# A change to a kernel

A Trainium2 kernel in raw Bass. Each change is traced through the code before it is run; then its result is given, and at the end why.

## The inputs

From the reference program:

~~~python
kernel_name = 'mk_gnn_resnorm_d1_gnn_r32_d9e19a'
~~~

The reference program's inputs, by name, type and shape:

~~~text
x: float32 [3125, 128]
src: int32 [50000]
dst: int32 [50000]
L0_gnn_q1_w: float32 [128, 256]
L0_gnn_q1_b: float32 [256]
L0_gnn_k1_w: float32 [128, 256]
L0_gnn_k1_b: float32 [256]
L0_gnn_v1_w: float32 [128, 256]
L0_gnn_v1_b: float32 [256]
L0_gnn_s1_w: float32 [128, 128]
L0_gnn_s1_b: float32 [128]
L0_gnn_q2_w: float32 [128, 256]
L0_gnn_q2_b: float32 [256]
L0_gnn_k2_w: float32 [128, 256]
L0_gnn_k2_b: float32 [256]
L0_gnn_v2_w: float32 [128, 256]
L0_gnn_v2_b: float32 [256]
L0_gnn_s2_w: float32 [128, 128]
L0_gnn_s2_b: float32 [128]
L0_gnn_lin1_w: float32 [128, 128]
L0_gnn_lin1_b: float32 [128]
L0_gnn_lin2_w: float32 [128, 128]
L0_gnn_lin2_b: float32 [128]
~~~

## The kernel

This version passes the check below. Parts that the changes do not touch are left out, as marked.

~~~python
import concourse.bass as bass
import numpy as np
from concourse import mybir
from concourse.alu_op_type import AluOpType as ALU
from contextlib import ExitStack
P = 128
NODES, EDGES, F, HEADS = 3125, 50000, 128, 2
CHUNKS = -(-EDGES // P)
BINS = -(-NODES // P)
SLOTS = BINS * P
PAD_NODE = SLOTS - 1
FULL = EDGES // P
TAIL = EDGES - FULL * P
CT = -(-CHUNKS // P)
SIZES = (26, 36, 44) + 4 * (48,) + (44, 40, 34)
STARTS = tuple(int(n) for n in np.cumsum((0,) + SIZES))
# ... lines 17 to 22 stand in the diff
DVE_EVERY = 6
TAIL_SLOTS = 24
# ... lines 25 to 31 stand in the diff
T_AHEAD = 2
LATE_ROWS, LATE_DST, LATE_MASKS = 1, 6, 7
NGR = -(-BINS // G)
C1 = F + 1
CW = HEADS * C1
ROW_SETS = -(-NBLK // G)
BIG = 1e30
# ... lines 39 to 45 stand in the diff
    k = min(G, BINS - g * G)
    return g * G, k, k * P
def program(nc, A, out):
    f32, i32, bf16 = mybir.dt.float32, mybir.dt.int32, mybir.dt.bfloat16
    ACT = mybir.ActivationFunctionType
    AX = mybir.AxisListType.X
    x_d, src_d, dst_d = A["x"], A["src"], A["dst"]
    h_d = nc.dram_tensor("h_rows", (SLOTS, F), f32, kind="Internal").ap()
    dl_d = nc.dram_tensor("local_dst_rows", (STEPS, P), bf16, kind="Internal").ap()
    ctx = ExitStack()
    with ctx:
        def sb(name, shape, dt=f32):
            return ctx.enter_context(nc.sbuf_tensor(name, shape, dt))
        def sem(name):
            return ctx.enter_context(nc.semaphore(name))
        x_rows = sb("x_rows", [P, BINS, F])
        xT = sb("xT", [P, SLOTS])
        gathered = sb("gathered", [P, RING, C1])
        table = sb("table", [P, BINS, 3, CW], bf16)
        acc = sb("acc", [P, BINS, CW])
# ... lines 66 to 80 left out
        src_i = tmp([CT, P], i32)
        dst_i = tmp([CT, P], i32)
        src_f = tmp([CT, P])
        dst_f = tmp([CT, P])
        before = tmp([CT, STEPS])
        sel = tmp([CT, STEPS])
        step_f = tmp([STEPS])
        step128 = tmp([STEPS])
        ends = sb("ends", [P, CT, ENDS])
        table_f = table[:, :, :, :].rearrange("p t a c -> p t (a c)").bitcast(f32)
        tmp = lender(table_f[:, 0:MASK_TILE, :].rearrange("p t c -> p (t c)"))
        wq = tmp([2, HEADS * F])
        wk = tmp([2, HEADS * F])
        wqT = tmp([4, F])
        wkT = tmp([4, C1])
        wlin = tmp([2, F])
        bq_wide = tmp([P])
        qk_bias = tmp([2, CW])
        tmp = lender(table_f[:, MASK_TILE:BINS, :].rearrange("p t c -> p (t c)"))
# ... lines 100 to 107 left out
        skip = tmp([BINS, F])
        tmp = lender(table_f[:, MASK_TILE:BINS, :].rearrange("p t c -> p (t c)"))
        h_out = [tmp([G, F]) for _ in range(2)]
        tmp = lender(gathered[:, :, :].rearrange("p s c -> p (s c)"))
        u_n = [tmp([G * HEADS, C1]) for _ in range(2)]
        uT = [tmp([HEADS, G * P]) for _ in range(2)]
        den = tmp([NGR, G * HEADS])
        rden = tmp([NGR, G * HEADS])
        stats = tmp([BINS, 6])
        mv = tmp([BINS, 2])
        vare = tmp([BINS])
        std = tmp([BINS])
        rstd = tmp([BINS])
        shift = tmp([BINS])
        prev_i = sb("prev_i", [P, CT], i32)
        lastbin_i = sb("lastbin_i", [P, CT], i32)
        prevbin_i = sb("prevbin_i", [P, CT], i32)
        chunk_f = sb("chunk_f", [P, CT])
        chunk128 = sb("chunk128", [P, CT])
# ... lines 127 to 135 stand in the diff
        carry_b = sb("carry_b", [2, STEPS])
        seg_f = sb("seg_f", [BLK, NBLK, P], bf16)
        seg_b = sb("seg_b", [BLK, NBLK, P], bf16)
        in_last = sb("in_last", [BLK, NBLK, P], bf16)
        in_first = sb("in_first", [BLK, NBLK, P], bf16)
        first_hot = sb("first_hot", [P, NBLK])
        ident = sb("ident", [P, P])
        ones = sb("ones", [2, P])
        zeros = sb("zeros", [P, CW])
        col_f = sb("col_f", [P, P])
        col_b = sb("col_b", [P, P], bf16)
        ncol_b = sb("ncol_b", [P, P], bf16)
        part_f = sb("part_f", [P, 1])
        wv = sb("wv", [P, 2, HEADS * F])
        wskip = sb("wskip", [P, 2, F])
        bq = sb("bq", [P, 2, HEADS])
        bk = sb("bk", [P, 2, HEADS])
        bias_rows = sb("bias_rows", [BR, 2, G * F])
# ... lines 154 to 157 left out
        dl_bc = sb("dl_bc", [P, 2, BC * P], bf16)
        hot_t = sb("hot_t", [P, 2, BC, P], bf16)
        apart = sb("apart", [P, UN, P], bf16)
        whot = sb("whot", [P, UN, HEADS, P])
# ... lines 162 to 181 left out
        ps = ctx.enter_context(nc.psum_tensor("ps", [P, 8, 512], f32))
        bank_t = [ps[:, i, :] for i in (0, 1, 2)]
        bank_u = [ps[:, i, :] for i in (3, 4, 5)]
        bank_s, bank_r = ps[:, 6, :], ps[:, 7, :]
        bank_x = [ps[:, 0, :], ps[:, 1, :]]
        bank_h1 = ps[:, 2, :]
# ... lines 188 to 194 stand in the diff
        shrink_ready shrink_d_ready factor_mm off_ready off_tp below_ready scan_step acc_clear
        x_tp xT_ready un_ready node_step uT_tp uT0_ready uT1_ready projected rows_read h_tp hT_ready
        skip_mm skip_read
        t_mm part1 left_ready part2 part3 var_ready std_ready shift_ready y_ready y_out""".split()
        S = {n: sem(n) for n in SEMS}
        got = [sem(f"got{k}") for k in range(GQ)]
        h_saved = [sem(f"h_saved{k}") for k in range(2)]
        rows_out = [sem(f"rows_out{k}") for k in range(ROW_SETS)]
# ... lines 203 to 209 stand in the diff
        AHEAD = {"ACT": 2, "DVE": 3}
        SCAN_LINKS = 9
        def chain(eng, s, base=0):
            n = [0]
            def link_(ins):
                n[0] += 1
                ins.then_inc(s, 1)
                eng.wait_ge(s, base + n[0])
            link_.n = n
            return link_
        def rev(t):
# ... lines 221 to 229 stand in the diff
                j = next((j for j in range(NBLK) if 0 <= t - STARTS[j + 1] < S_SLOTS), None)
                k = max((j for j in range(NBLK) if STARTS[j + 1] + S_SLOTS <= t), default=None)
                n = 0
                if k is not None:
                    since, width = t - STARTS[k + 1] - S_SLOTS + 1, (SIZES + (TAIL_SLOTS,))[k + 1]
                    n = min(STARTS[k] + SIZES[k] * since // width, STARTS[k + 1]) - c
                yield (t if t < STEPS else None), ((j, t - STARTS[j + 1]) if j is not None else None), range(c, c + n)
# ... lines 237 to 241 left out
        for a, _, cs in slots():
            for c in cs:
                by_dve[c] = a is None or c % DVE_EVERY == 1
        def made(l, c, dve):
# ... lines 246 to 260 stand in the diff
                for t in range(1, CT):
                    n = min(P, CHUNKS - t * P)
                    sp.dma_start(prev_i[0:n, t:t + 1],
                                 lastcol[t * P - 1:t * P - 1 + n, :]).then_inc(S["edges_in"], 16)
            sp.dma_start(x_rows[:, 0:BINS - 1, :],
                         x_d[0:(BINS - 1) * P, :].rearrange("(t p) f -> p t f", p=P)).then_inc(S["x_in"], 16)
            sp.dma_start(x_rows[0:NODES - (BINS - 1) * P, BINS - 1, :],
                         x_d[(BINS - 1) * P:NODES, :]).then_inc(S["x_in"], 16)
            def store_rows(w):
                sp.wait_ge(S["rb_ready"], w + 1)
                for j in range(G * w, min(G * (w + 1), NBLK)):
                    sp.dma_start(dl_d[STARTS[j]:STARTS[j + 1], :], dl_rb[0:SIZES[j], j, :]).then_inc(rows_out[w], 16)
            store_rows(0)
            dl_flat = dl_d.rearrange("(o s) e -> o (s e)", o=1)
            per_layer = STEPS // BC
            for l in range(2):
                for q in range(per_layer):
# ... lines 278 to 281 left out
                    if n >= 2:
                        sp.wait_ge(S["hot_t_ready"], n - 1)
                    w = BLOCK_OF[(q + 1) * BC - 1] // G
                    if l == 0 and (q == 0 or w != BLOCK_OF[q * BC - 1] // G):
                        sp.wait_ge(rows_out[w], 16 * len(range(G * w, min(G * (w + 1), NBLK))))
                    sp.dma_start(dl_bc[:, n % 2, :],
                                 dl_flat[:, q * BC * P:(q + 1) * BC * P].to_broadcast([P, BC * P])
                                 ).then_inc(dl_in[n % 2], 16)
                if l == 0:
                    for g in range(NGR):
                        t0, k, _ = group(g)
                        sp.wait_ge(S["rows_read"], g + 1)
                        sp.dma_start(h_d.rearrange("(t p) f -> p t f", p=P)[:, t0:t0 + k, :],
                                     h_out[g % 2][:, 0:k, :]).then_inc(h_saved[g % 2], 16)
            for g in range(NGR):
                t0, k, _ = group(g)
                sp.wait_ge(S["y_ready"], g + 1)
                if t0 + k < BINS:
                    sp.dma_start(out[t0 * P:(t0 + k) * P, :].rearrange("(t p) f -> p t f", p=P),
                                 x_rows[:, t0:t0 + k, :]).then_inc(S["y_out"], 16)
                else:
                    assert k == 1
                    sp.dma_start(out[t0 * P:NODES, :], x_rows[0:NODES - t0 * P, t0, :]).then_inc(S["y_out"], 16)
# ... lines 305 to 352 stand in the diff
                        return A[f"L0_gnn_{NAMES[n][l]}_b"]
                    for n, t in enumerate((bq, bk)):
                        act.dma_start(t[:, l, :], bias(n).rearrange("(h k) -> k h", h=HEADS)).then_inc(S["weights_in"], 16)
                    for t in range(G):
                        act.dma_start(bias_rows[HEADS * t:HEADS * (t + 1), l, t * F:(t + 1) * F],
                                      bias(2).rearrange("(h k) -> h k", h=HEADS)).then_inc(S["weights_in"], 16)
                    for n in (3, 4):
                        act.dma_start(bias_rows[BR - 5 + n:BR - 4 + n, l, :].rearrange("o (t k) -> o t k", t=G),
                                      bias(n).rearrange("(o a k) -> o a k", o=1, a=1).to_broadcast([1, G, F])
                                      ).then_inc(S["weights_in"], 16)
            for m in range(4):
                act.wait_ge(S["weights_tp"], m + 1)
                nc.scalar.copy(wqT[:, m, :], bank_t[m % 2][:, 0:F])
                nc.scalar.copy(wkT[:, m, 0:F], bank_t[m % 2][:, F:2 * F]).then_inc(S["weights_tp_copied"], 1)
            def row_set(w):
                act.wait_ge(S["prep_copied"], w + 3)
# ... lines 369 to 371 left out
            for m in range(4):
                l, h = divmod(m, 2)
                act.wait_ge(S["qk_mm"], m + 1)
                nc.scalar.mul(qk[:, l, h * C1:(h + 1) * C1], bank_u[m % 2][:, 0:C1], F ** -0.5)
                nc.scalar.mul(qk_bias[:, l, h * C1:(h + 1) * C1], bank_u[m % 2][:, 256:256 + C1],
                              F ** -0.5).then_inc(S["qk_ready"], 1)
# ... lines 378 to 381 left out
            def split(l, k):
                n = l * BINS + k
                if k < BINS:
# ... lines 385 to 396 left out
            def scan(l, j, piece):
                s, r = l * NBLK + j, SIZES[j]
                if piece == 0:
                    act.wait_ge(S["row_tp"], s + 1)
                    nc.scalar.copy(a_row[0:r, :, :].rearrange("p h e -> p (h e)"),
                                   bank_s[0:r, 0:2 * P]).then_inc(S["row_ready"], 1)
# ... lines 403 to 406 left out
                if piece == 8:
                    act.wait_ge(S["off_tp"], s + 1)
                    nc.scalar.copy(below[:, j % 2, :, 0:r], bank_s[:, 256:256 + 2 * r].rearrange("p (h e) -> p h e", h=HEADS)
                                   ).then_inc(S["below_ready"], 1)
            def far_apart(l, c):
                if l * STEPS + c >= UN:
                    act.wait_ge(S["whot_ready"], l * STEPS + c - UN + 1)
                nc.scalar.activation(apart[:, c % UN, :], col_b[:, :], ACT.Square,
                                     bias=ndl_e[:, c:c + 1]).then_inc(S["apart_act"], 1)
            def weigh(l, c):
# ... lines 417 to 423 left out
                if n >= UN:
                    act.wait_ge(S["u_ready"], n - UN + 1)
                for h in range(HEADS):
                    o = c - STARTS[j]
                    last = nc.scalar.activation(whot[:, c % UN, h, :], apart[:, c % UN, :], ACT.Exp, scale=FAR,
                                                bias=below[:, j % 2, h, o:o + 1])
                last.then_inc(S["whot_ready"], 1)
            for l in range(2):
                for k in range(T_AHEAD + 1):
                    split(l, k)
                for t, (a, s, cs) in enumerate(slots()):
# ... lines 435 to 438 left out
                    if a is not None and a + T_AHEAD + 1 <= BINS:
                        split(l, a + T_AHEAD + 1)
                    k = None if a is None else a - LATE_MASKS - 2
                    if k is not None and 0 <= k < BINS:
# ... lines 443 to 445 left out
                    if s is not None:
# ... lines 447 to 452 left out
                for g in range(NGR + 3):
# ... lines 454 to 468 left out
                    if l == 1 and 2 <= g < NGR + 2:
                        t0, k, _ = group(g - 2)
                        act.wait_ge(S["var_ready"], g - 1)
                        nc.scalar.activation(std[:, t0:t0 + k], vare[:, t0:t0 + k], ACT.Sqrt).then_inc(S["std_ready"], 1)
                    if l == 1 and g >= 3:
                        t0, k, _ = group(g - 3)
                        act.wait_ge(S["shift_ready"], g - 2)
                        for t in range(t0, t0 + k):
                            last = nc.scalar.activation(x_rows[:, t, :], x_rows[:, t, :], ACT.Identity,
                                                        scale=rstd[:, t:t + 1], bias=shift[:, t:t + 1])
                        last.then_inc(S["y_ready"], 1)
# ... lines 480 to 492 stand in the diff
                else:
                    for j in range(G * (r - 2), min(G * (r - 1), NBLK)):
                        for t in range(CT):
                            last = nc.tensor.matmul(b[0:SIZES[j], (j % G) * P:(j % G + 1) * P],
                                                    sel[:, t, STARTS[j]:STARTS[j + 1]], dst_f[:, t, :],
                                                    start=(t == 0), stop=(t == CT - 1))
                last.then_inc(S["prep_mm"], 1)
            def x_tiles(g):
                t0, k, w = group(g)
                if g >= 2:
                    pe.wait_ge(S["xT_ready"], g - 1)
                for t in range(k):
# ... lines 505 to 512 stand in the diff
                if m >= 2:
                    pe.wait_ge(S["weights_tp_copied"], m - 1)
                nc.tensor.transpose(bank_t[m % 2][:, 0:F], wq[:, l, h * F:(h + 1) * F], ident[:, :])
                nc.tensor.transpose(bank_t[m % 2][:, F:2 * F], wk[:, l, h * F:(h + 1) * F],
                                    ident[:, :]).then_inc(S["weights_tp"], 1)
# ... lines 518 to 528 left out
            pe.wait_ge(S["x_in"], 32)
            for g in range(NGR):
                x_tiles(g)
            def late_prepare(a):
# ... lines 533 to 535 left out
                if a == LATE_DST - 1:
                    prepare(PREP - 1)
                if a == LATE_MASKS:
                    pe.wait_ge(S["prep_copied"], PREP)
                    nc.tensor.matmul(bank_r[:, 0:STEPS], ones[0:1, :], firsts[0:1], start=True, stop=True
                                     ).then_inc(S["first_mm"], 1)
            def make_t(l, k):
                n = l * BINS + k
# ... lines 544 to 556 left out
            def make_skip(l, g):
                t0, k, _ = group(g)
# ... lines 559 to 565 left out
            def step_t(l, t, b):
                n = l * STEPS + t
                if t % BC == 0:
                    pe.wait_ge(S["hot_t_ready"], n // BC + 1)
                if n >= NB:
                    pe.wait_ge(S["alpha_ready"], n - NB + 1)
                for part in range(3):
                    last = nc.tensor.matmul(bank_t[n % NB][:, 0:CW], hot_t[:, n // BC % 2, t % BC, :],
# ... lines 574 to 587 stand in the diff
                if piece == 0:
                    pe.wait_ge(S["alpha_ready"], l * STEPS + STARTS[j + 1])
                    for h in range(HEADS):
                        last = nc.tensor.transpose(bank_s[0:r, h * P:(h + 1) * P], alpha[:, j % 2, h, 0:r], ident[:, :])
                    last.then_inc(S["row_tp"], 1)
                if piece == 2:
                    pe.wait_ge(S["m_end_ready"], s + 1)
                    for n in range(2):
                        last = nc.tensor.transpose(bank_r[0:2, n * 64:n * 64 + r], m_end[0:r, 2 * n:2 * n + 2],
                                                   ident[0:r, 0:r])
                    last.then_inc(S["m_end_tp"], 1)
                if piece == 4:
                    pe.wait_ge(S["link_m_ready"], s + 1)
                    for n in range(2):
                        last = nc.tensor.transpose(bank_r[0:r, 256 + 2 * n:258 + 2 * n], link_m[:, n, 0:r],
                                                   ident[0:2, 0:2])
                    last.then_inc(S["link_tp"], 1)
                if piece == 6:
                    pe.wait_ge(S["shrink_d_ready"], s + 1)
                    nc.tensor.matmul(bank_r[:, 300:302], ones[:, :], shrink_d[:, :],
                                     start=True, stop=True).then_inc(S["factor_mm"], 1)
                if piece == 7:
                    pe.wait_ge(S["off_ready"], s + 1)
                    for h in range(HEADS):
                        last = nc.tensor.transpose(bank_s[:, 256 + h * r:256 + (h + 1) * r], a_off[0:r, h, :],
                                                   ident[0:r, 0:r])
                    last.then_inc(S["off_tp"], 1)
            for l in range(2):
                for k in range(T_AHEAD + 2):
                    make_t(l, k)
                b = {}
                for t, (a, s, cs) in enumerate(slots()):
                    if l == 0:
                        late_prepare(a)
                    if a is not None:
# ... lines 623 to 637 stand in the diff
                    if g < NGR:
                        t0, k, w = group(g)
                        m = l * NGR + g
                        if g == 0:
                            pe.wait_ge(S["skip_read"], (l + 1) * NGR)
# ... lines 643 to 646 left out
                        nc.tensor.transpose(bank_w[0:k * HEADS, g % 2 * P:(g % 2 + 1) * P],
                                            u_n[g % 2][:, 0:k * HEADS, F], ident[:, :])
                        for h in range(HEADS):
                            for t in range(k):
                                last = nc.tensor.transpose((bank_x[g % 2], bank_h1)[h][:, t * P:(t + 1) * P],
                                                           u_n[g % 2][:, t * HEADS + h, 0:F], ident[:, :])
                        last.then_inc(S["uT_tp"], 1)
                    if 1 <= g <= NGR:
# ... lines 655 to 663 left out
                        for t in range(k):
                            o = bank_p[q % 2][:, t * P:(t + 1) * P]
                            for h in range(HEADS):
                                last = nc.tensor.matmul(o, uT[q % 2][:, h, t * P:(t + 1) * P],
                                                        wv[:, l, h * F:(h + 1) * F], start=False,
                                                        stop=(t == k - 1 and h == HEADS - 1))
                        last.then_inc(S["projected"], 1)
                    if l == 0 and g >= 2:
# ... lines 672 to 676 left out
                        for t in range(k):
                            last = nc.tensor.transpose(bank_b[:, t * P:(t + 1) * P], h_out[q % 2][:, t, :], ident[:, :])
                        last.then_inc(S["h_tp"], 1)
        @block.vector
        def _(dve):
# ... lines 682 to 709 stand in the diff
            last.then_inc(S["sel_ready"], 1)
            V.tensor_copy(col_b[:, :], col_f[:, :])
            V.tensor_scalar(ncol_b[:, :], col_f[:, :], -1.0, None, ALU.mult)
            V.memset(ones[:, :], 1.0)
            V.memset(run_b[:, :], -BIG)
# ... lines 715 to 729 stand in the diff
                dve.wait_ge(S["prep_mm"], w + 3)
                for j in range(G * w, min(G * (w + 1), NBLK)):
                    last = V.tensor_scalar(dl_r[0:SIZES[j], j, :],
                                           banks[w % 2][0:SIZES[j], (j % G) * P:(j % G + 1) * P],
                                           part128[0:SIZES[j], 0:1], float(STARTS[j] * P), ALU.subtract, ALU.subtract)
                copied(2 + w, last)
# ... lines 736 to 740 left out
            V.tensor_tensor(wskip[:, :, :], wskip[:, :, :], wlin[:, :, :], ALU.add)
            dve.wait_ge(S["qk_ready"], 4)
            step(V.tensor_copy(bias3[0:65, :, :], qk_bias[0:65]))
            step(V.tensor_tensor(qk_bias[0:65], qk_bias[0:65], bias3[0:65, :, :], ALU.subtract))
            V.tensor_copy(bias3[32:33, :, :], qk_bias[32:33])
            step(V.tensor_copy(bias3[64:65, :, :], qk_bias[64:65]))
            step(V.tensor_tensor(qk_bias[64:65], qk_bias[64:65], bias3[64:65, :, :], ALU.subtract))
            V.tensor_copy(bias3[64:65, :, :], qk_bias[64:65]).then_inc(S["bias_ready"], 1)
            def split(l, k):
                n = l * BINS + k
                if k < BINS:
# ... lines 752 to 760 left out
            def penalty(o, i):
                return V.tensor_scalar(o, i, 1.0, BIG, ALU.subtract, ALU.mult)
            def masks():
                V.tensor_tensor(same[:, :, 0:P - 1], dl_r[:, :, 1:P], dl_r[:, :, 0:P - 1], ALU.is_equal)
                V.tensor_tensor(in_last[:, :, :], dl_r, dl_r[:, :, P - 1:P].to_broadcast([BLK, NBLK, P]), ALU.is_equal)
                V.tensor_tensor(in_first[:, :, :], dl_r, dl_r[:, :, 0:1].to_broadcast([BLK, NBLK, P]), ALU.is_equal)
                V.tensor_tensor(link[:, 1:STEPS], lasts[:, 0:STEPS - 1], firsts[:, 1:STEPS], ALU.is_equal)
                step(V.tensor_tensor(single, firsts, lasts, ALU.is_equal))
# ... lines 769 to 771 left out
                V.tensor_tensor(carry_f[:, :], link[:, 0:STEPS], single, ALU.mult)
                step(V.tensor_tensor(joined, link[:, 1:STEPS + 1], single, ALU.mult))
# ... lines 774 to 776 left out
                step(penalty(carry_b[:, :], rev(joined)))
            def first_hots():
                dve.wait_ge(S["first_mm"], 1)
                for j in range(NBLK):
                    last = V.tensor_scalar(first_hot[:, j:j + 1], bank_r[:, STARTS[j]:STARTS[j] + 1], part_f[:, 0:1], None,
                                           ALU.is_equal)
                last.then_inc(S["masks_ready"], 1)
            def late_prepare(a):
# ... lines 785 to 787 left out
                if a == LATE_DST:
                    dve.wait_ge(S["prep_mm"], PREP)
                    copied(PREP - 1, V.tensor_tensor(ndl_e[:, :], step128, banks[(PREP - 1) % 2][:, 0:STEPS],
                                                     ALU.subtract))
                if a == LATE_MASKS:
                    dve.wait_ge(S["prep_copied"], PREP)
                    masks()
                if a == LATE_MASKS + 1:
                    first_hots()
            def one_hot_t(q):
# ... lines 798 to 813 stand in the diff
                n = l * STEPS + c
                if n >= UN:
                    dve.wait_ge(S["whot_ready"], n - UN + 1)
                V.tensor_scalar(apart[:, c % UN, :], ncol_b[:, :], ndl_e[:, c:c + 1], None,
                                ALU.not_equal).then_inc(S["apart_dve"], 1)
            def read_skip(l, g):
# ... lines 820 to 824 left out
                else:
                    rows = x_rows[:, t0:t0 + k, :]
                    V.tensor_tensor(rows, rows, product, ALU.add).then_inc(S["skip_read"], 1)
            def step_add(l, c, b):
                n = l * STEPS + c
                if n >= 1:
                    dve.wait_ge(S["u_added"], n)
                dve.wait_ge(S["u_ready"], n + 1)
                bin_acc = acc[:, bass.ds(b, 1), :].rearrange("p o c -> p (o c)")
                V.tensor_tensor(bin_acc, bank_u[n % NB][:, 0:CW], bin_acc, ALU.add).then_inc(S["u_added"], 1)
            def scan(l, j, piece):
                s = l * NBLK + j
                ln = chain(dve, S["scan_step"], s * SCAN_LINKS + {1: 0, 3: 1, 5: 4, 6: 6, 7: 7}.get(piece, 0))
                p0, r = STARTS[j], SIZES[j]
                if piece == 1:
                    dve.wait_ge(S["row_ready"], s + 1)
                    for n, mask in enumerate((in_last, in_first)):
                        last = V.tensor_tensor(a_end[0:r, 2 * n:2 * n + 2, :], a_row[0:r, :, :],
                                               mask[0:r, j:j + 1, :].to_broadcast([r, HEADS, P]), ALU.add)
                    ln(last)
                    V.tensor_reduce(m_end[0:r, :], a_end[0:r, :, :], AX, ALU.max).then_inc(S["m_end_ready"], 1)
                if piece == 3:
                    dve.wait_ge(S["m_end_tp"], s + 1)
                    V.tensor_tensor_scan(run_f[:, 1:r + 1], carry_f[:, p0:p0 + r], bank_r[0:2, 0:r],
                                         run_f[:, 0:1], ALU.add, ALU.max)
                    ln(V.tensor_tensor_scan(rev(run_b[:, BLK - r:BLK]), carry_b[:, STEPS - p0 - r:STEPS - p0],
                                            rev(bank_r[0:2, 64:64 + r]),
                                            -BIG, ALU.add, ALU.max))
                    V.tensor_tensor(link_m[:, 0, 0:r], run_f[:, 0:r], linkneg[:, p0:p0 + r], ALU.add)
                    V.tensor_tensor(link_m[:, 1, 0:r], run_b[:, BLK - r + 1:BLK + 1], linkneg[:, p0 + 1:p0 + r + 1],
                                    ALU.add).then_inc(S["link_m_ready"], 1)
                    ln(V.scalar_tensor_tensor(out=drop[:, 0:1], in0=run_b[:, BLK - r:BLK - r + 1], scalar=run_f[:, 0:1],
                                              in1=run_f[:, 0:1], op0=ALU.max, op1=ALU.subtract))
                    V.tensor_tensor(drop[:, 1:2], drop[:, 0:1], link[:, p0:p0 + 1], ALU.mult).then_inc(S["drop_ready"], 1)
                    ln(V.tensor_copy(run_f[:, 0:1], run_f[:, r:r + 1]))
                if piece == 5:
                    dve.wait_ge(S["link_tp"], s + 1)
                    ln(V.tensor_copy(link_c[0:r, :], bank_r[0:r, 256:260]))
                    dve.wait_ge(S["shrink_ready"], s + 1)
                    V.tensor_scalar(shrink_d[:, :], ident[0:2, 0:2], shrink[:, 0:1], None,
                                    ALU.mult).then_inc(S["shrink_d_ready"], 1)
                    for h in range(HEADS):
                        V.tensor_tensor_scan(max_f[0:r, h, :], seg_f[0:r, j, :], a_row[0:r, h, :],
                                             link_c[0:r, h:h + 1], ALU.add, ALU.max)
                        last = V.tensor_tensor_scan(rev(max_b[0:r, h, :]), seg_b[0:r, j, :], rev(a_row[0:r, h, :]),
                                                    link_c[0:r, 2 + h:3 + h], ALU.add, ALU.max)
# ... lines 871 to 876 left out
                if piece == 7:
                    dve.wait_ge(S["factor_mm"], s + 1)
                    ln(V.tensor_scalar(shrink_1[:, :], bank_r[:, 300:302], 1.0, None, ALU.subtract))
                    V.tensor_scalar(factor[:, :], shrink_1[:, :], first_hot[:, j:j + 1], 1.0,
                                    ALU.mult, ALU.add).then_inc(S["scan_step"], 1)
            def rescale(l, j, b):
                s = l * NBLK + j
                dve.wait_ge(S["scan_step"], (s + 1) * SCAN_LINKS)
                if s > 0:
                    dve.wait_ge(S["u_added"], l * STEPS + STARTS[j])
                for h in range(HEADS):
                    o = acc[:, bass.ds(b, 1), h * C1:(h + 1) * C1].rearrange("p o c -> p (o c)")
                    last = V.tensor_scalar(o, o, factor[:, h:h + 1], None, ALU.mult)
                last.then_inc(S["ends_ready"], 1)
                dve.wait_ge(S["ends_ready"], s + 1)
            step(V.memset(run_f[:, 0:1], -BIG))
            for l in range(2):
                if l == 1:
                    step(V.memset(run_f[:, 0:1], -BIG))
# ... lines 896 to 898 left out
                q0 = l * (STEPS // BC)
                one_hot_t(q0)
                for t, (a, s, cs) in enumerate(slots()):
                    if l == 0:
                        late_prepare(a)
                    if a is not None:
                        if a + T_AHEAD + 1 <= BINS:
# ... lines 906 to 929 stand in the diff
                    t0, k, _ = group(g)
                    m = l * NGR + g
                    sums = acc[:, t0:t0 + k, :].rearrange("p t (h c) -> p (t h) c", h=HEADS)
                    d, r = den[:, g, 0:2 * k], rden[:, g, 0:2 * k]
# ... lines 934 to 936 left out
                    ln(V.tensor_scalar(d, sums[:, :, F], 1e-16, float(HEADS), ALU.add, ALU.mult))
                    ln(V.reciprocal(r, d))
                    V.tensor_tensor(u_n[g % 2][:, 0:2 * k, :], sums,
                                    r.rearrange("p (t o) -> p t o", o=1).to_broadcast([P, 2 * k, C1]),
                                    ALU.mult).then_inc(S["un_ready"], 1)
                normalise(0)
                for g in range(NGR + 3):
# ... lines 944 to 951 left out
                    if 2 <= g < NGR + 2:
# ... lines 953 to 955 left out
                        if l == 0:
# ... lines 957 to 959 left out
                            V.tensor_tensor(h_out[q % 2][:, 0:k, :], skip[:, t0:t0 + k, :],
                                            bank_p[q % 2][:, 0:w].rearrange("p (t f) -> p t f", t=k),
                                            ALU.add).then_inc(S["rows_read"], 1)
                        else:
                            rows = x_rows[:, t0:t0 + k, :]
                            V.tensor_tensor(rows, rows, bank_p[q % 2][:, 0:w].rearrange("p (t f) -> p t f", t=k),
                                            ALU.add).then_inc(S["rows_read"], 1)
# ... lines 967 to 969 left out
                            step(last)
                            for t in range(t0, t0 + k):
                                last = V.bn_aggr(mv[:, t, :], stats[:, t, :])
                            step(last)
                            V.tensor_scalar(vare[:, t0:t0 + k], mv[:, t0:t0 + k, 1], EPS_LN, None,
                                            ALU.add).then_inc(S["var_ready"], 1)
                    if l == 1 and g >= 3:
                        t0, k, _ = group(g - 3)
                        dve.wait_ge(S["std_ready"], g - 2)
                        step(V.reciprocal(rstd[:, t0:t0 + k], std[:, t0:t0 + k]))
                        V.scalar_tensor_tensor(out=shift[:, t0:t0 + k], in0=mv[:, t0:t0 + k, 0], scalar=-1.0,
                                               in1=rstd[:, t0:t0 + k], op0=ALU.mult, op1=ALU.mult
                                               ).then_inc(S["shift_ready"], 1)
_INS = ["x", "src", "dst"] + [f"L0_gnn_{n}_{k}" for n in ("q1", "k1", "v1", "s1", "q2", "k2", "v2", "s2", "lin1", "lin2")
# ... lines 984 to 999 left out
~~~

## The check

Each version is built for the chip and then run in the instruction-level simulator with its race detector on. The run must end, and the outputs must be finite and agree with the reference within bounds. A version can fail by a data race, a semaphore race, a deadlock, NaN or inf, wrong values, a read of memory that it has not written, or a refusal by the build. The simulator fills memory that was never written with NaN and refuses most reads of bytes that still belong to an earlier tile.

## Change 1, to the kernel above

~~~diff
--- before.py
+++ after.py
@@ -17,6 +17,7 @@
 NBLK, BLK, STEPS = len(SIZES), max(SIZES), STARTS[-1]
 RING = 98
 UN = 4
+RB = 8
 BC = 8
 GQ = 8
 S_SLOTS = 9
@@ -25,7 +26,7 @@
 NB = 3
 G = 4
 BR = G * HEADS + 2
-ENDS = 65
+ENDS = 97
 MASK_TILE = 12
 PE_AHEAD = 1
 SKIP_SLOT, SKIP_EVERY = 5, 3
@@ -39,7 +40,9 @@
 EPS_LN = 1e-5
 FAR = -1e4
 BLOCK_OF = tuple(j for j in range(NBLK) for _ in range(SIZES[j]))
-assert CHUNKS + BINS - 1 <= STEPS and STEPS % BC == 0
+assert CHUNKS + BINS - 1 <= STEPS and STEPS % BC == 0 and STEPS % RB == 0
+SPAN = BINS - 1
+assert RING > SPAN + max(SIZES) + S_SLOTS + 1 and CHUNKS < 4 * RING
 assert LATE_ROWS + 2 * (ROW_SETS - 1) < LATE_DST and LATE_MASKS + T_AHEAD + 2 <= MASK_TILE
 assert LATE_MASKS + 2 + BINS <= SIZES[0] + S_SLOTS
 def group(g):
@@ -127,9 +130,11 @@
         key = sb("key", [P, CT])
         keyprev = sb("keyprev", [P, CT])
         part128 = sb("part128", [P, 1])
-        src_e = sb("src_e", [P, STEPS], i32)
+        src_e = sb("src_e", [P, CT * P], i32)
+        ring_f = sb("ring_f", [P, 3, CT])
         ndl_e = sb("ndl_e", [P, STEPS])
         bin_i = sb("bin_i", [1, STEPS], i32)
+        slot_i = sb("slot_i", [1, STEPS], i32)
         link = sb("link", [2, STEPS + 1])
         linkneg = sb("linkneg", [2, STEPS + 1])
         carry_f = sb("carry_f", [2, STEPS])
@@ -188,7 +193,7 @@
         bank_p = [ps[:, 3, :], ps[:, 4, :]]
         bank_b = ps[:, 5, :]
         bank_w = ps[:, 7, :]
-        SEMS = """pads_set consts_set edges_in x_in weights_in dve_step ident_ready sel_ready prep_mm
+        SEMS = """src_pad pads_set frame_set consts_set src_in edges_in src_ready src_tp src_e_ready x_in weights_in dve_step ident_ready sel_ready prep_mm
         prep_copied rb_ready first_mm masks_ready ones_set weights_tp weights_tp_copied wk_bias
         bq_ready qk_mm qk_ready bias_ready hot_t_ready t_ready alpha_ready apart_act apart_dve whot_ready
         u_ready u_added row_tp row_ready ends_ready m_end_ready m_end_tp link_m_ready link_tp drop_ready
@@ -203,7 +208,7 @@
         dl_in = [sem(f"dl_in{k}") for k in range(2)]
         banks = [bank_s, bank_r]
         block = ctx.enter_context(nc.Block())
-        N_EDGE_DMA = 6 + CT
+        N_EDGE_DMA = 3 + CT
         N_WEIGHT_DMA = 2 * (5 + 2 + G + 2)
         PREP = 3 + ROW_SETS
         NAMES = [("q1", "q2"), ("k1", "k2"), ("v1", "v2"), ("s1", "s2"), ("lin1", "lin2")]
@@ -221,9 +226,16 @@
             return t[:, ::-1]
         def bins_of(etype, step):
             _, v = nc.values_load_multi_w_load_instructions(
-                bin_i[0:1, step:step + UN], engines=[etype], min_val=0, max_val=BINS - 1,
+                bin_i[0:1, step:step + RB], engines=[etype], min_val=0, max_val=BINS - 1,
                 skip_runtime_bounds_check_because="a step's bin is step - chunk, within 0..24 by the staircase")
             return v
+        def slots_of(etype, step):
+            _, v = nc.values_load_multi_w_load_instructions(
+                slot_i[0:1, step:step + RB], engines=[etype], min_val=0, max_val=RING - 1,
+                skip_runtime_bounds_check_because="a chunk's slot is its number modulo RING")
+            return v
+        def newest(t):
+            return min(t, CHUNKS - 1)
         def slots():
             t = c = 0
             while c < STEPS:
@@ -246,15 +258,16 @@
             return l * by_dve.count(dve) + by_dve[:c + 1].count(dve)
         @block.sync
         def _(sp):
-            sp.wait_ge(S["pads_set"], 4)
             three = (CT - 1) * P
-            for d, t in ((dst_d, dst_i), (src_d, src_i)):
+            for d, t, s, pads in ((src_d, src_i, S["src_in"], S["src_pad"]), (dst_d, dst_i, S["edges_in"], S["pads_set"])):
                 sp.dma_start(t[:, 0:CT - 1, :],
-                             d[0:three * P].rearrange("(t p e) -> p t e", p=P, e=P)).then_inc(S["edges_in"], 16)
+                             d[0:three * P].rearrange("(t p e) -> p t e", p=P, e=P)).then_inc(s, 16)
+                sp.wait_ge(pads, 1)
                 sp.dma_start(t[0:FULL - three, CT - 1, :],
-                             d[three * P:FULL * P].rearrange("(p e) -> p e", e=P)).then_inc(S["edges_in"], 16)
+                             d[three * P:FULL * P].rearrange("(p e) -> p e", e=P)).then_inc(s, 16)
                 sp.dma_start(t[FULL - three:FULL - three + 1, CT - 1, 0:TAIL],
-                             d[FULL * P:EDGES].rearrange("(p e) -> p e", p=1)).then_inc(S["edges_in"], 16)
+                             d[FULL * P:EDGES].rearrange("(p e) -> p e", p=1)).then_inc(s, 16)
+            sp.wait_ge(S["pads_set"], 3)
             with nc.allow_non_contiguous_dma(reason="one value of each chunk"):
                 lastcol = dst_d[0:FULL * P].rearrange("(c e) -> c e", e=P)[:, P - 1:P]
                 sp.dma_start(prev_i[1:P, 0:1], lastcol[0:P - 1, :]).then_inc(S["edges_in"], 16)
@@ -305,48 +318,49 @@
             sp.wait_ge(S["y_out"], 16 * NGR)
         @block.gpsimd
         def _(pool):
+            def iota(t, step, n, base_step):
+                return nc.gpsimd.iota(t, [[step, n]], base=0, channel_multiplier=base_step,
+                                      allow_small_or_imprecise_dtypes=True)
+            nc.gpsimd.memset(src_i[:, CT - 1, :], 0).then_inc(S["src_pad"], 1)
+            iota(col_f[:, :], 1, P, 0)
+            iota(part_f[:, :], 0, 1, 1).then_inc(S["frame_set"], 1)
             nc.gpsimd.memset(dst_i[:, CT - 1, :], PAD_NODE).then_inc(S["pads_set"], 1)
-            nc.gpsimd.memset(src_i[:, CT - 1, :], 0).then_inc(S["pads_set"], 1)
             nc.gpsimd.memset(prev_i[:, 0:1], 0)
             nc.gpsimd.memset(prev_i[:, 1:CT], PAD_NODE).then_inc(S["pads_set"], 1)
             nc.gpsimd.memset(x_rows[:, BINS - 1, :], 0.0).then_inc(S["pads_set"], 1)
             nc.gpsimd.memset(bias_rows[:, :, :], 0.0).then_inc(S["pads_set"], 1)
             nc.gpsimd.memset(ratio[:, :, :], 1.0)
             nc.gpsimd.memset(ends[:, :, :], 0.0)
-            def iota(t, step, n, base_step):
-                return nc.gpsimd.iota(t, [[step, n]], base=0, channel_multiplier=base_step,
-                                      allow_small_or_imprecise_dtypes=True)
             nc.gpsimd.memset(zeros[:, :], 0.0)
             iota(chunk_f[:, :], P, CT, 1)
             iota(chunk128[:, :], P * P, CT, P)
             iota(step_f, 1, STEPS, 0)
             iota(step128, P, STEPS, 0)
-            iota(part128[:, :], 0, 1, P)
-            iota(col_f[:, :], 1, P, 0)
-            iota(part_f[:, :], 0, 1, 1).then_inc(S["consts_set"], 1)
+            iota(part128[:, :], 0, 1, P).then_inc(S["consts_set"], 1)
             nc.gpsimd.memset(gathered[:, :, F:C1], 1.0).then_inc(S["ones_set"], 1)
-            pool.wait_ge(S["prep_copied"], 1)
             for l, rows in enumerate((x_d, h_d)):
                 if l == 1:
                     for k in range(2):
                         pool.wait_ge(h_saved[k], 16 * len(range(k, NGR, 2)))
                     nc.gpsimd.memset(gathered[:, :, F:C1], 1.0).then_inc(S["ones_set"], 1)
-                for t in range(STEPS):
-                    n = l * STEPS + t
-                    if t >= RING:
-                        pool.wait_ge(S["u_ready"], n - RING + 1)
+                for c in range(CHUNKS):
+                    n = l * CHUNKS + c
+                    if l == 0 and c % P == 0 and c <= P:
+                        pool.wait_ge(S["src_e_ready"], c // P + 1)
+                    if c >= RING:
+                        pool.wait_ge(S["u_ready"], l * STEPS + c - RING + SPAN + 1)
                     if n >= GQ:
                         pool.wait_ge(got[n % GQ], 16 * (n // GQ))
                     nc.gpsimd.indirect_dma_start(
-                        out=gathered[:, t % RING, 0:F], out_offset=None, in_=rows[:, :],
-                        in_offset=bass.IndirectOffsetOnAxis(ap=src_e[:, t:t + 1], axis=0),
+                        out=gathered[:, c % RING, 0:F], out_offset=None, in_=rows[:, :],
+                        in_offset=bass.IndirectOffsetOnAxis(ap=src_e[:, c:c + 1], axis=0),
                     ).then_inc(got[n % GQ], 16)
         @block.scalar
         def _(act):
             for l in range(2):
                 for n, t in enumerate((wq, wk, wv, wskip, wlin)):
                     act.dma_start(t[:, l, :], A[f"L0_gnn_{NAMES[n][l]}_w"][:, :]).then_inc(S["weights_in"], 16)
-            act.wait_ge(S["pads_set"], 5)
+            act.wait_ge(S["pads_set"], 4)
             with nc.allow_non_contiguous_dma(reason="biases as columns"):
                 for l in range(2):
                     def bias(n):
@@ -480,13 +494,19 @@
         @block.tensor
         def _(pe):
             PE = mybir.EngineType.PE
-            pe.wait_ge(S["sel_ready"], 1)
+            pe.wait_ge(S["ident_ready"], 1)
+            pe.wait_ge(S["src_ready"], 1)
+            nc.tensor.transpose(bank_t[0][:, 0:P], src_f[:, 0, :], ident[:, :]).then_inc(S["src_tp"], 1)
             def prepare(r):
                 if r >= 2:
                     pe.wait_ge(S["prep_copied"], r - 1)
                 b = banks[r % 2]
-                if r in (0, 1, PREP - 1):
-                    src = {0: src_f, 1: ends}.get(r, dst_f)
+                if r == 0:
+                    pe.wait_ge(S["src_ready"], 2)
+                    for t in range(1, CT):
+                        last = nc.tensor.transpose(b[:, t * P:(t + 1) * P], src_f[:, t, :], ident[:, :])
+                elif r in (1, PREP - 1):
+                    src = ends if r == 1 else dst_f
                     for t in range(CT):
                         last = nc.tensor.matmul(b[0:ENDS if r == 1 else P, 0:STEPS], src[:, t, :], sel[:, t, :],
                                                 start=(t == 0), stop=(t == CT - 1))
@@ -505,8 +525,9 @@
                     last = nc.tensor.transpose(bank_x[g % 2][:, t * P:(t + 1) * P], x_rows[:, t0 + t, :], ident[:, :])
                 last.then_inc(S["x_tp"], 1)
             prepare(0)
+            pe.wait_ge(S["sel_ready"], 1)
             prepare(1)
-            pe.wait_ge(S["ident_ready"], 1)
+            pe.wait_ge(S["src_e_ready"], 1)
             pe.wait_ge(S["weights_in"], 16 * N_WEIGHT_DMA)
             for m in range(4):
                 l, h = divmod(m, 2)
@@ -574,14 +595,15 @@
                                             table[:, bass.ds(b, 1), part, :].rearrange("p o c -> p (o c)"),
                                             start=(part == 0), stop=(part == 2))
                 last.then_inc(S["t_ready"], 1)
-            def step_u(l, c):
+            def step_u(l, c, slot):
                 n = l * STEPS + c
                 if n >= NB:
                     pe.wait_ge(S["u_added"], n - NB + 1)
                 pe.wait_ge(S["whot_ready"], n + 1)
                 for h in range(HEADS):
                     last = nc.tensor.matmul(bank_u[n % NB][:, h * C1:(h + 1) * C1], whot[:, c % UN, h, :],
-                                            gathered[:, c % RING, :], start=True, stop=True)
+                                            gathered[:, bass.ds(slot, 1), :].rearrange("p o c -> p (o c)"),
+                                            start=True, stop=True)
                 last.then_inc(S["u_ready"], 1)
             def scan(l, j, piece):
                 s, r = l * NBLK + j, SIZES[j]
@@ -623,15 +645,17 @@
                         if a + T_AHEAD + 2 < BINS:
                             make_t(l, a + T_AHEAD + 2)
                         for k in range(a + PE_AHEAD if a else 0, min(a + PE_AHEAD + 1, STEPS)):
-                            if k % UN == 0:
+                            if k % RB == 0:
                                 b = bins_of(PE, k)
                             if k < BINS:
                                 pe.wait_ge(S["part3"], l * BINS + k + 1)
-                            step_t(l, k, b[k % UN])
+                            step_t(l, k, b[k % RB])
                     if s is not None:
                         scan(l, *s)
                     for c in cs:
-                        step_u(l, c)
+                        if c % RB == 0:
+                            slot = slots_of(PE, c)
+                        step_u(l, c, slot[c % RB])
                     if skip_group(t, 0) is not None:
                         make_skip(l, skip_group(t, 0))
                 for g in range(NGR + 2):
@@ -682,28 +706,45 @@
             DVE = mybir.EngineType.DVE
             V = nc.vector
             step = chain(dve, S["dve_step"])
+            dve.wait_ge(S["frame_set"], 1)
+            V.tensor_scalar(ident[:, :], col_f[:, :], part_f[:, 0:1], None, ALU.is_equal).then_inc(S["ident_ready"], 1)
+            dve.wait_ge(S["src_in"], 16 * 3)
+            V.tensor_copy(src_f[:, 0, :], src_i[:, 0, :]).then_inc(S["src_ready"], 1)
+            V.tensor_copy(src_f[:, 1:CT, :], src_i[:, 1:CT, :]).then_inc(S["src_ready"], 1)
+            dve.wait_ge(S["src_tp"], 1)
+            V.tensor_copy(src_e[:, 0:P], bank_t[0][:, 0:P]).then_inc(S["src_e_ready"], 1)
+            def copied(r, ins):
+                ins.then_inc(S["prep_copied"], 1)
+            dve.wait_ge(S["prep_mm"], 1)
+            copied(0, V.tensor_copy(src_e[:, P:CT * P], bank_s[:, P:CT * P]))
             dve.wait_ge(S["consts_set"], 1)
             V.memset(dl_r, 0.0)
             step(V.memset(ones_b[:, :], 0.0))
             for k in (0, 32, 64):
                 V.memset(ones_b[k:k + 1, :], 1.0)
-            V.tensor_scalar(ident[:, :], col_f[:, :], part_f[:, 0:1], None, ALU.is_equal).then_inc(S["ident_ready"], 1)
             dve.wait_ge(S["edges_in"], 16 * N_EDGE_DMA)
             V.tensor_scalar(lastbin_i[:, :], dst_i[:, :, P - 1], 7, None, ALU.arith_shift_right)
             V.tensor_scalar(prevbin_i[:, :], prev_i[:, :], 7, None, ALU.arith_shift_right)
-            step(V.tensor_copy(src_f[:, :, :], src_i[:, :, :]))
+            step(V.tensor_scalar(ring_f[:, 0, :], chunk_f[:, :], float(CHUNKS - 1), None, ALU.min))
+            V.tensor_scalar(ring_f[:, 1, :], ring_f[:, 0, :], float(RING), None, ALU.is_ge)
             V.tensor_tensor(key[:, :], lastbin_i[:, :], chunk_f[:, :], ALU.add)
             V.scalar_tensor_tensor(out=keyprev[:, :], in0=prevbin_i[:, :], scalar=-1.0, in1=chunk_f[:, :],
                                    op0=ALU.add, op1=ALU.add)
             for t in range(CT):
                 last = V.tensor_scalar(dst_f[:, t, :], dst_i[:, t, :], chunk128[:, t:t + 1], None, ALU.add)
             step(last)
+            for m in (2, 3):
+                last = V.scalar_tensor_tensor(out=ring_f[:, 1 + m % 2, :], in0=ring_f[:, 0, :], scalar=float(m * RING),
+                                              in1=ring_f[:, 2 - m % 2, :], op0=ALU.is_ge, op1=ALU.add)
+                step(last)
             for t in range(CT):
                 last = V.tensor_scalar(before[:, t, :], step_f, key[:, t:t + 1], None, ALU.is_le)
             step(last)
             V.tensor_copy(ends[:, :, 0:2], dst_f[:, :, 0:1].to_broadcast([P, CT, 2]))
             V.tensor_copy(ends[:, :, 32:34], dst_f[:, :, P - 1:P].to_broadcast([P, CT, 2]))
             V.tensor_copy(ends[:, :, 64], chunk_f[:, :])
+            V.scalar_tensor_tensor(out=ends[:, :, 96], in0=ring_f[:, 2, :], scalar=-float(RING), in1=ring_f[:, 0, :],
+                                   op0=ALU.mult, op1=ALU.add)
             for t in range(CT):
                 last = V.scalar_tensor_tensor(out=sel[:, t, :], in0=step_f, scalar=keyprev[:, t:t + 1],
                                               in1=before[:, t, :], op0=ALU.is_gt, op1=ALU.mult)
@@ -715,15 +756,12 @@
             V.memset(link[:, :], 0.0)
             V.memset(seg_f[:, :, 0:1], 0.0)
             V.memset(seg_b[:, :, 0:1], 0.0)
-            def copied(r, ins):
-                ins.then_inc(S["prep_copied"], 1)
-            dve.wait_ge(S["prep_mm"], 1)
-            copied(0, V.tensor_copy(src_e[:, :], bank_s[:, 0:STEPS]))
             dve.wait_ge(S["weights_in"], 16 * N_WEIGHT_DMA)
             V.tensor_copy(wkT[:, :, F], bk[:, :, :].rearrange("p l h -> p (l h)")).then_inc(S["wk_bias"], 1)
             V.tensor_copy(bq_wide, bq[:, 0, 0:1].to_broadcast([P, P])).then_inc(S["bq_ready"], 1)
             dve.wait_ge(S["prep_mm"], 2)
             V.tensor_tensor(bin_i[:, :], step_f[0:1], bank_r[64:65, 0:STEPS], ALU.subtract)
+            V.tensor_copy(slot_i[:, :], bank_r[96:97, 0:STEPS])
             V.tensor_tensor(firsts, bank_r[0:2, 0:STEPS], step128[0:2], ALU.subtract)
             copied(1, V.tensor_tensor(lasts, bank_r[32:34, 0:STEPS], step128[0:2], ALU.subtract))
             def row_set(w):
@@ -798,16 +836,18 @@
                 dve.wait_ge(dl_in[q % 2], 16 * (q // 2 + 1))
                 V.tensor_scalar(hot_t[:, q % 2, :, :].rearrange("p k e -> p (k e)"), dl_bc[:, q % 2, :],
                                 part_f[:, 0:1], None, ALU.is_equal).then_inc(S["hot_t_ready"], 1)
-            def step_alpha(l, t):
+            def step_alpha(l, t, slot):
                 n, j = l * STEPS + t, BLOCK_OF[t]
+                m = l * CHUNKS + newest(t)
                 if n >= 2:
                     dve.wait_ge(S["alpha_ready"], n - 1)
-                dve.wait_ge(got[n % GQ], 16 * (n // GQ + 1))
+                if t == newest(t):
+                    dve.wait_ge(got[m % GQ], 16 * (m // GQ + 1))
                 dve.wait_ge(S["t_ready"], n + 1)
                 for h in range(HEADS):
                     last = V.scalar_tensor_tensor(
                         out=junk[:, t % 2, h, :], in0=bank_t[n % NB][:, h * C1:(h + 1) * C1], scalar=1.0,
-                        in1=gathered[:, t % RING, :], op0=ALU.mult, op1=ALU.mult,
+                        in1=gathered[:, bass.ds(slot, 1), :].rearrange("p o c -> p (o c)"), op0=ALU.mult, op1=ALU.mult,
                         accum_out=alpha[:, j % 2, h, t - STARTS[j]:t - STARTS[j] + 1])
                 last.then_inc(S["alpha_ready"], 1)
             def far_apart(l, c):
@@ -906,24 +946,26 @@
                             split(l, a + T_AHEAD + 1)
                         if a % BC == 1 and a // BC + 1 < STEPS // BC:
                             one_hot_t(q0 + a // BC + 1)
-                        step_alpha(l, a)
+                        if a % RB == 0:
+                            slot = slots_of(DVE, a)
+                        step_alpha(l, a, slot[a % RB])
                     if s is not None:
                         scan(l, *s)
                     for c in cs:
                         if c == 0:
                             dve.wait_ge(S["acc_clear"], (l + 1) * BINS)
                         else:
-                            step_add(l, c - 1, b[(c - 1) % UN])
+                            step_add(l, c - 1, b[(c - 1) % RB])
                         for k in range(c + AHEAD["DVE"] if c else 0, min(c + AHEAD["DVE"] + 1, STEPS)):
                             if by_dve[k]:
                                 far_apart(l, k)
-                        if c % UN == 0:
+                        if c % RB == 0:
                             b = bins_of(DVE, c)
                         if c in STARTS:
-                            rescale(l, BLOCK_OF[c], b[c % UN])
+                            rescale(l, BLOCK_OF[c], b[c % RB])
                     if skip_group(t, 1) is not None:
                         read_skip(l, skip_group(t, 1))
-                step_add(l, STEPS - 1, b[UN - 1])
+                step_add(l, STEPS - 1, b[RB - 1])
                 dve.wait_ge(S["u_added"], (l + 1) * STEPS)
                 dve.wait_ge(S["skip_read"], (l + 1) * NGR)
                 def normalise(g):
~~~

### Trace

1. Hunks in order.
- RB = 8 is added; ENDS goes from 65 to 97; new asserts and SPAN.
- src_e widens to [P, 512]; ring_f [P, 3, CT] and slot_i [1, STEPS] are added.
- Semaphores src_pad, frame_set, src_in, src_ready, src_tp and src_e_ready are added; N_EDGE_DMA becomes 3 + CT.
- bins_of loads RB values; slots_of and newest are new.
- SP reorders the edge loads, src first, on src_in.
- Pool reorders its memsets and iotas; the gathers run over chunks instead of steps.
- PE transposes src_f into bank_t[0] and bank_s; step_u indexes the ring by a register.
- DVE builds ident and src_e early, computes ring_f, fills ends[:, :, 96], copies slot_i, and indexes gathered by register in step_alpha.

2. Constants. CHUNKS = 391, BINS = 25, FULL = 390, TAIL = 80, CT = 4, STEPS = 416. STEPS % 8 = 0. RING 98 > 24 + 48 + 9 + 1 = 82, and 391 < 392. The asserts hold. SBUF growth is 384 + 48 + 1664 + 512 bytes, about 2.6 KiB per partition; the total cannot be formed, since allocations are left out.

3. Are the SP waits right? src_in gets three increments of 16, and DVE waits for 48. The first src DMA touches tiles 0 to 2 and needs no pad; the second follows `sp.wait_ge(pads, 1)` on src_pad, raised by the src_i memset. For dst, pads_set 1 is the dst_i memset, 2 is prev_i, 3 is x_rows, 4 is bias_rows. SP waits for 3 before prev_i and x_rows; ACT waits for 4 before the biases. edges_in counts 3 for dst, 1 for prev_i column 0, then t = 1..3: 7 = 3 + CT. These close.

4. Is the early transpose ordered? ident is written after frame_set, and PE waits on ident_ready and src_ready 1. The transpose fills bank_t[0][:, 0:128]; DVE waits on src_tp before reading it. prepare(0) waits for src_ready 2 and fills bank_s columns 128 to 511, inside one 2 KiB bank. DVE reads after prep_mm 1. The weight transposes reuse bank_t[0] only after `pe.wait_ge(S["src_e_ready"], 1)`, so the DVE read has finished. Closed.

5. Who raises src_e_ready for the gathers? Pool has `if l == 0 and c % P == 0 and c <= P: pool.wait_ge(S["src_e_ready"], c // P + 1)`. At c = 0 it needs 1; at c = 128 it needs 2. DVE gives 1 by the copy into src_e[:, 0:P]. The second copy is `copied(0, V.tensor_copy(src_e[:, P:CT * P], bank_s[:, P:CT * P]))`, and copied does only `ins.then_inc(S["prep_copied"], 1)`. The name is new in this diff, so no unchanged line that is left out can increment it. It stops at 1. Pool therefore waits for ever at chunk 128, and step_alpha at t = 128 waits for got of chunk 128. If the run gets that far, it hangs.

6. The ring slot arithmetic, on DVE, comes earlier. ring_f[0] = min(chunk_f, 390), followed by a link. Then `V.tensor_scalar(ring_f[:, 1, :], ring_f[:, 0, :], float(RING), None, ALU.is_ge)` writes plane 1. The loop `for m in (2, 3)` has `out=ring_f[:, 1 + m % 2, :]` and `in1=ring_f[:, 2 - m % 2, :]`.
- m = 2: out is plane 1, in1 is plane 2.
- m = 3: out is plane 2, in1 is plane 1.
Who writes plane 2 before m = 2? Only the m = 3 trip writes it. ring_f is a new name with its own allocation, so no left-out line can write it, and no memset covers it. The m = 2 trip reads 4 fp32 values on each of 128 partitions that were never written, and it overwrites the is_ge result in plane 1 without using it.

7. What follows from that read? The memory holds NaN, so if the read went through, plane 1 would become NaN, m = 3 would make plane 2 NaN, and `ends[:, :, 96]` would become NaN. The prepare(1) matmul would carry it to bank_r[96:97], and slot_i would be converted from NaN. The read itself is the first thing wrong.

8. Does the output row placement hold otherwise? ENDS = 97 puts the new row at partition 96, a quadrant start, and slot_i sits at partition 0 as bin_i does from partition 64. The copy precedes the instruction that raises prep_copied for round 1, and prepare(3) waits for prep_copied 2 on PE before any slot load. Legal and ordered.

9. Ring reuse. Chunk c waits for u_ready of l*416 + c - 98 + 25. Chunk c - 98 is last used at step c - 98 + 24, so the slot is free. A step uses chunks from t - 24 to t; DVE waits for got of chunk t, having waited for all earlier ones, and past chunk 390 all have landed. For c = 98 the wait is 25, a step far behind the alphas. No fault here.

10. The bins: b and slot reload on multiples of 8, and b[(c - 1) % RB] at c = 8 is used before the reload. The last add uses b[7], since 415 % 8 = 7. Good.

11. Weighing. Two faults are certain. The read of ring_f plane 2 comes in DVE preparation, before sel, before any step. The Pool wait at chunk 128 would come later, after many steps that need slot_i. Neither depends on timing. The forecast is a failure at the never-written read in the m = 2 trip, with NaN as its visible trace and the hang behind it.

Verdict before the run: it reads memory that it has not written, or goes out of bounds (chance of passing: 2 in 100).

### Result

The version read memory that it had not written, or went out of bounds.

~~~text
RuntimeError: Attempt to read data for sbuf tensor ring_f (id: 21) accessed memory that's uninitialized
~~~

## Trying a fix

Step 6 found the fault the message names: `ring_f`, whose plane 2 the `m = 2` trip reads unwritten. Storing the first comparison in plane 2 repairs the alternation and its final reader. Step 5's missing second `src_e_ready` is cured by waiting on `prep_copied`, which that copy already raises.

~~~diff
--- before.py
+++ after.py
@@ -347,5 +347,5 @@
                     n = l * CHUNKS + c
                     if l == 0 and c % P == 0 and c <= P:
-                        pool.wait_ge(S["src_e_ready"], c // P + 1)
+                        pool.wait_ge(S[("src_e_ready", "prep_copied")[c // P]], 1)
                     if c >= RING:
                         pool.wait_ge(S["u_ready"], l * STEPS + c - RING + SPAN + 1)
@@ -727,5 +727,5 @@
             V.tensor_scalar(prevbin_i[:, :], prev_i[:, :], 7, None, ALU.arith_shift_right)
             step(V.tensor_scalar(ring_f[:, 0, :], chunk_f[:, :], float(CHUNKS - 1), None, ALU.min))
-            V.tensor_scalar(ring_f[:, 1, :], ring_f[:, 0, :], float(RING), None, ALU.is_ge)
+            V.tensor_scalar(ring_f[:, 2, :], ring_f[:, 0, :], float(RING), None, ALU.is_ge)
             V.tensor_tensor(key[:, :], lastbin_i[:, :], chunk_f[:, :], ALU.add)
             V.scalar_tensor_tensor(out=keyprev[:, :], in0=prevbin_i[:, :], scalar=-1.0, in1=chunk_f[:, :],
~~~

Plane 2 is written and linked before `m = 2`; plane 1 then holds two comparisons and plane 2 all three, so chunk 390 gets slot 390 - 294 = 96. Chunk 128 waits for `prep_copied` 1, raised by the copy of columns 128 to 511. No space or increment is added. The remaining risk is a fault among the register-indexed ring accesses, never yet reached by a run, or in a left-out line; the printed counts close. Chance of passing: 85 in 100.

The patched version passed the check.

The run confirms the two hunks together in the simulator; neither was run alone, and the patched version was not run on a chip. The patch cures both faults and keeps the whole change: the early transposes, the gathers by chunk and the register-indexed ring. Pool's second wait waits for no DVE instruction later than the copy it needs. By the code, a second increment of `src_e_ready` on a later DVE instruction, with Pool's wait left as it was, would also serve; that was not run.

## Why change 1 failed

The check's own rule decides the first fault: a version can fail by a read of memory that it has not written, and the `m = 2` trip's input on DVE is such a read. Before the change there was no `ring_f`, and the ring slot was the Python constant `t % RING`.

The second fault has its own rule: a wait ends only if the increments of its semaphore reach its value. Before the change, Pool waited once for `prep_copied` 1, raised by the copy of all of `src_e`.

A chip would be harmed (not run): whatever lay in plane 2 would enter the slot numbers, and `slots_of` skips the runtime bounds check. Independently, Pool's unmet wait would stop the gathers at chunk 128.

The trace in hindsight. The forecast was right, and step 6 decided it. Step 7's path to `slot_i` follows the code, though the run stopped at the read, so none of it was seen. Step 5's second fault is real in the printed code; no run showed the hang, since the first fault ended the run and the patch mended both. Step 8 leans on left-out lines: the wait for `prep_copied` 2 follows from `r - 1`, but the call of prepare(3) is not printed. The failing run reached neither the weight transposes of step 4 nor the ring reuse of step 9; the patched version's run supports them, and the other ordering checks of steps 3 and 4, in the simulator.

To carry over. When a loop ping-pongs between two planes chosen by parity, work out both indices for the first trip and check that the plane it reads is the one seeded before the loop; for a new semaphore, count its increments against the largest value waited for.
